# A change to a kernel

A Trainium2 kernel in raw Bass. Each change is traced through the code before it is run; then its result is given, and at the end why.

## The inputs

From the reference program:

~~~python
kernel_name = 'mk_hybrid_d4_jaxref_r8_7088c0'
~~~

The reference program's inputs, by name, type and shape:

~~~text
L0_attn_a_x: float32 [4, 512, 128]
L0_attn_a_c_attn_w: float32 [384, 128]
L0_attn_a_c_attn_b: float32 [384]
L0_attn_a_q2l_w: float32 [32, 8]
L0_attn_a_q2l_b: float32 [32]
L0_attn_a_kv2l_w: float32 [32, 8]
L0_attn_a_kv2l_b: float32 [32]
L0_attn_a_l2o_w: float32 [8, 32]
L0_attn_a_l2o_b: float32 [8]
L0_attn_a_wqk_w: float32 [32, 32]
L0_attn_a_wqk_b: float32 [32]
L0_attn_a_cproj_w: float32 [128, 128]
L0_attn_a_cproj_b: float32 [128]
L0_attn_b_w_qkv: float32 [384, 128]
L0_attn_b_w_fc: float32 [128, 128]
L0_attn_b_b_fc: float32 [128]
L0_attn_b_gamma: float32 [128]
L0_attn_b_beta: float32 [128]
L0_ffn_Wg: float32 [128, 8]
L0_ffn_W1: float32 [8, 128, 176]
L0_ffn_W2: float32 [8, 128, 176]
L0_ffn_W3: float32 [8, 176, 128]
L0_ffn_Ws1: float32 [128, 352]
L0_ffn_Ws2: float32 [128, 352]
L0_ffn_Ws3: float32 [352, 128]
L1_attn_a_norm_w: float32 [128]
L1_attn_a_a: float32 [16, 64, 64]
L1_attn_a_b: float32 [16, 8, 64]
L1_attn_a_c: float32 [16, 64, 8]
L1_attn_a_skip: float32 [16, 8]
L1_attn_a_w_out: float32 [128, 128]
L1_attn_a_b_out: float32 [128]
L1_attn_b_Wqkv: float32 [384, 128]
L1_attn_b_bqkv: float32 [384]
L1_attn_b_Wproj: float32 [128, 128]
L1_attn_b_bproj: float32 [128]
L1_attn_b_scale: float32 []
L1_ffn_router_weight: float32 [16, 128]
L1_ffn_e_bias: float32 [16]
L1_ffn_gate_w: float32 [16, 64, 128]
L1_ffn_up_w: float32 [16, 64, 128]
L1_ffn_down_w: float32 [16, 128, 64]
L1_ffn_sh_gate_w: float32 [128, 128]
L1_ffn_sh_up_w: float32 [128, 128]
L1_ffn_sh_down_w: float32 [128, 128]
L2_attn_a_in_proj_w: float32 [512, 128]
L2_attn_a_conv_w: float32 [256, 4]
L2_attn_a_conv_b: float32 [256]
L2_attn_a_x_proj_w: float32 [96, 256]
L2_attn_a_dt_proj_w: float32 [256, 64]
L2_attn_a_dt_proj_b: float32 [256]
L2_attn_a_A_log: float32 [256, 16]
L2_attn_a_D: float32 [256]
L2_attn_a_out_proj_w: float32 [128, 256]
L2_attn_b_in_proj_w: float32 [512, 128]
L2_attn_b_conv_w: float32 [256, 4]
L2_attn_b_conv_b: float32 [256]
L2_attn_b_x1_proj_w: float32 [40, 256]
L2_attn_b_dt1_proj_w: float32 [256, 8]
L2_attn_b_dt1_proj_b: float32 [256]
L2_attn_b_A1_log: float32 [256, 16]
L2_attn_b_D1: float32 [256]
L2_attn_b_x2_proj_w: float32 [40, 256]
L2_attn_b_dt2_proj_w: float32 [256, 8]
L2_attn_b_dt2_proj_b: float32 [256]
L2_attn_b_A2_log: float32 [256, 16]
L2_attn_b_D2: float32 [256]
L2_attn_b_out_proj_w: float32 [128, 256]
L2_ffn_w1_w: float32 [512, 128]
L2_ffn_w1_s: float32 [512]
L2_ffn_w2_w: float32 [512, 128]
L2_ffn_w2_s: float32 [512]
L2_ffn_h1_w: float32 [512, 512]
L2_ffn_h1_s: float32 [512]
L2_ffn_h2_w: float32 [512, 512]
L2_ffn_h2_s: float32 [512]
L2_ffn_w3_w: float32 [128, 512]
L2_ffn_w3_s: float32 [128]
L3_attn_a_Wq: float32 [256, 128]
L3_attn_a_Wk: float32 [256, 128]
L3_attn_a_Wv: float32 [256, 128]
L3_attn_a_Wo: float32 [128, 256]
L3_attn_b_Wk: float32 [128, 128]
L3_attn_b_Wv: float32 [128, 128]
L3_attn_b_Wr: float32 [128, 128]
L3_attn_b_Wo: float32 [128, 128]
L3_attn_b_time_decay: float32 [128]
L3_attn_b_time_first: float32 [128]
L3_ffn_phi_w: float32 [2048, 128]
L3_ffn_phi_b: float32 [2048]
L3_ffn_expert_w: float32 [64, 128, 128]
L3_ffn_expert_b: float32 [64, 128]
~~~

## The kernel

This version passes the check below. Parts that the changes do not touch are left out, as marked.

~~~python
from contextlib import ExitStack, contextmanager
import numpy as np
import concourse.bass as bass
from concourse import mybir
F32 = mybir.dt.float32
BF16 = mybir.dt.bfloat16
F16 = mybir.dt.float16
U32 = mybir.dt.uint32
ALU = mybir.AluOpType
ACT = mybir.ActivationFunctionType
AX = mybir.AxisListType
P = 128
BATCH, TIME = 4, 512
TOKENS = BATCH * TIME
CHUNK = 512
CHUNKS = TOKENS // CHUNK
# ... lines 17 to 21 left out
class Core:
    def __init__(self, nc):
        self.nc = nc
        self.count = 0
        self.spent = []
        self.fetch = None
@contextmanager
def stage(g, semaphores):
# ... lines 30 to 32 left out
    with ExitStack() as ctx:
        def sb(name, shape, dtype=F32):
            return ctx.enter_context(nc.sbuf_tensor(f"{name}_{n}", shape, dtype))
        sems = [nc.alloc_semaphore(f"{name}_{n}") for name in semaphores.split()]
        if g.spent:
            nc.clear_and_free_semaphores(g.spent)
        yield sb, sems
        g.spent = sems
def warm(nc, g, home, count):
    for _ in range(count):
        nc.tensor.matmul(home, g.ident_bf, g.bf_small[:, 0:CHUNK], start=True, stop=True)
def chunk(tensor, b):
    return tensor[:, bass.ds(b * CHUNK, CHUNK)]
def fixed(tensor, j):
# ... lines 47 to 54 stand in the diff
        if self.arrived:
            pe.wait_ge(self.arrived[c], 16)
        nc.tensor.matmul(self.centre[c], g.centre, fixed(g.resid, c), start=True, stop=True).then_inc(self.centred, 1)
    def mean_chunk(self, pe, c):
        nc, g = self.g.nc, self.g
        pe.wait_ge(self.squared, c + 1)
        if c >= 2:
            pe.wait_ge(self.logged, c - 1)
        nc.tensor.matmul(self.var[c % 2], g.mean_of, self.sq[:, c, :], start=True, stop=True).then_inc(self.var_ready, 1)
    def tensor(self, pe, first=0, last=CHUNKS):
        for c in range(first, last):
            if c == first:
                self.centre_chunk(pe, c)
            if c + 1 < last:
                self.centre_chunk(pe, c + 1)
            self.mean_chunk(pe, c)
    def scalar(self, act, first=0, last=CHUNKS):
        nc, g = self.g.nc, self.g
        def square(c):
            act.wait_ge(self.centred, c + 1)
            nc.scalar.activation(self.sq[:, c, :], self.centre[c], ACT.Square).then_inc(self.squared, 1)
        def invert(c):
            act.wait_ge(self.var_ready, c + 1)
            nc.scalar.activation(self.rstd[:, c, :], self.var[c % 2], ACT.Ln, bias=g.eps5).then_inc(self.logged, 1)
            act.wait_ge(self.logged, c + 1)
            nc.scalar.activation(self.rstd[:, c, :], self.rstd[:, c, :], ACT.Exp, scale=-0.5).then_inc(self.rstd_ready, 1)
        if first == 0:
            nc.scalar.preload_act_table_set("natural_log_exp_and_others")
        for c in range(first, last):
            if c == first:
                square(c)
            if c + 1 < last:
                square(c + 1)
            invert(c)
# ... lines 89 to 95 stand in the diff
    ITEMS = STEP * QT
    TURNS = CHUNKS * GROUPS
    RING, VALUES, FIRST = 12, 3, 1
    SCALE = LAT ** -0.5
    PARTS_DMA = 12 * 16
    MAXIMA = slice(96, 96 + 2 * STEP)
    with stage(g, InnerNorm.SEMAPHORES + " table_cast qkv_ready qkv_kept lat_ready turned roped qk_ready x_kept q1_kept k1_kept rest_ready k2_kept q2_kept low_kept "
                  "vlat_ready vl_kept v2_ready v_kept stacked0 stacked1 cleared score_ready max_ready maxt_ready hi_kept m_placed "
                  "st_ready exp_ready weighed logged inv_ready y_kept out_ready resid_done biased bounced_k bounced_q rows_set "
                  "max_twice sums_kept den_ready choice_made trimmed") as (sb, sems):
        (qkv_ready, qkv_kept, lat_ready, turned, roped, qk_ready, x_kept, q1_kept, k1_kept, rest_ready, k2_kept, q2_kept, low_kept,
         vlat_ready, vl_kept, v2_ready, v_kept, stacked0, stacked1, cleared, score_ready, max_ready, maxt_ready, hi_kept, m_placed,
         st_ready, exp_ready, weighed, logged, inv_ready, y_kept, out_ready, resid_done, biased, bounced_k, bounced_q, rows_set,
         max_twice, sums_kept, den_ready, choice_made, trimmed) = sems[7:]
        table_cast = sems[6]
        stacked, bounced = (stacked0, stacked1), (bounced_k, bounced_q)
        spread = nc.dram_tensor("a_spread", (GROUPS, 2, 3, P, CHUNK), BF16).ap()
# ... lines 113 to 135 left out
        norm = InnerNorm(g, sems[:6], bank[2:6], bank[0:2], pt[:, 0:CHUNKS, :], pt[:, CHUNKS:2 * CHUNKS, :], g.x_loaded)
# ... lines 137 to 147 left out
        with nc.Block() as block:
            @block.tensor
            def _(pe):
# ... lines 151 to 160 left out
                def latents(i, m):
# ... lines 162 to 170 left out
                    else:
                        pe.wait_ge(turned, m * 4 + 1)
# ... lines 173 to 175 left out
                    elif i:
                        pe.wait_ge(turned, m * 4 + 2)
                    nc.tensor.matmul(high(m), w[src + "_s"][:, at], qkv[:, i, :], start=True, stop=True).then_inc(lat_ready, 1)
                def queries(m):
                    pe.wait_ge(turned, m * 4 + 4)
                    pe.wait_ge(roped, m * 2 + 1)
                    nc.tensor.matmul(high(m), w["wqk"], qr[:, :], start=True, stop=True).then_inc(qk_ready, 1)
                def value_latents(m):
                    c, grp = m // GROUPS, m % GROUPS
                    pe.wait_ge(qkv_kept, c * 3 + 3)
                    pe.wait_ge(turned, m * 4 + 3)
# ... lines 187 to 281 left out
                for i in range(TURNS * ITEMS + 3):
                    m, n = i // ITEMS, i % ITEMS
                    ahead, nxt = m + 2 < TURNS, m + 1 < TURNS
                    third, turn = m + 3 < TURNS, (m + 3) % GROUPS == 0
# ... lines 286 to 326 left out
            def _(act):
# ... lines 328 to 379 left out
                for i in range(TURNS * ITEMS):
# ... lines 381 to 385 left out
                    nc.scalar.activation(pt[:, i % RING, kt * P:CHUNK], bank[i % 2][:, kt * P:CHUNK], ACT.Exp,
                                         scale=SCALE).then_inc(exp_ready, 1)
# ... lines 388 to 449 left out
            def _(dve):
                def rope(i, m):
# ... lines 452 to 454 left out
                    nc.vector.scalar_tensor_tensor(out=rc[:, :], in0=low(m), scalar=w[bias], in1=w["cos"],
                                                   op0=ALU.add, op1=ALU.mult).then_inc(turned, 1)
                    dve.wait_ge(lat_ready, m * 4 + 2 * i + 2)
                    nc.vector.scalar_tensor_tensor(out=rs[:, :], in0=high(m), scalar=w[bias + "_s"], in1=w["sin"],
                                                   op0=ALU.add, op1=ALU.mult).then_inc(turned, 1)
                    dve.wait_ge(turned, m * 4 + 2 * i + 2)
# ... lines 461 to 466 left out
                def left(i, m):
# ... lines 468 to 470 left out
                    nc.vector.tensor_tensor(rest[:, i, :], (kr, x)[i][:, :], (kp, qp)[i][:, m % 2, 0, :], ALU.subtract).then_inc(rest_ready, 1)
                def third(i, m):
# ... lines 473 to 475 left out
                    nc.vector.tensor_tensor((kp, qp)[i][:, m % 2, 2, :], rest[:, i, :], (kp, qp)[i][:, m % 2, 1, :],
                                            ALU.subtract).then_inc(low_kept, 1)
# ... lines 478 to 495 left out
                def place_maxima(m):
                    dve.wait_ge(hi_kept, m + 1)
                    nc.vector.scalar_tensor_tensor(out=qs1[MAXIMA, m % GROUPS, :, :],
# ... lines 499 to 501 left out
                                                   op0=ALU.mult, op1=ALU.subtract).then_inc(m_placed, 1)
# ... lines 503 to 510 left out
                dve.wait_ge(g.loaded["l0a"], 16)
# ... lines 512 to 529 left out
                dve.wait_ge(g.loaded["c32"], 16)
# ... lines 531 to 535 left out
                for m in range(TURNS):
                    ahead, nxt = m + 2 < TURNS, m + 1 < TURNS
                    further, turn = m + 3 < TURNS, (m + 3) % GROUPS == 0
# ... lines 539 to 569 left out
def chosen(nc, link, sb, name, values, pick, width):
    top = sb(f"{name}_top", [P, TILES, 8])
# ... lines 572 to 580 left out
    return top, rest
def linked(dve, step, between):
    count = [0]
    def link(ins):
        count[0] += 1
        ins.then_inc(step, 1)
        between(count[0])
        dve.wait_ge(step, count[0])
    def skip():
        count[0] += 1
    return link, skip
class TopTwoRouter:
# ... lines 593 to 598 stand in the diff
    def scalar(self, nc, act, step):
        act.wait_ge(step, 5)
        nc.scalar.activation(self.e[:], self.e[:], ACT.Exp).then_inc(step, 1)
    def vector(self, nc, dve, step, sb, scores, weights, between):
        link, skip = linked(dve, step, between)
        top, picked = chosen(nc, link, sb, "r_e", scores[:], 2, 8)
        den = sb("r_den", [P, TILES])
        wide = [P, TILES, 8]
        link(nc.vector.tensor_tensor(self.e[:], scores[:], top[:, :, 0:1].broadcast_to(wide), ALU.subtract))
        dve.wait_ge(step, 6)
        skip()
        link(nc.vector.tensor_tensor(picked[:], picked[:], self.e[:], ALU.mult))
        link(nc.vector.tensor_reduce(den[:], picked[:], AX.X, ALU.add))
        link(nc.vector.reciprocal(den[:], den[:]))
        return nc.vector.tensor_tensor(weights, picked[:], den[:].unsqueeze(2).broadcast_to(wide), ALU.mult)
class GroupedRouter:
# ... lines 615 to 620 stand in the diff
        self.g = g
    def scalar(self, nc, act, step):
        pass
    def vector(self, nc, dve, step, sb, scores, weights, between):
        link, _ = linked(dve, step, between)
        wide = [P, TILES, 16]
        biased = sb("r_biased", wide)
# ... lines 628 to 652 left out
        link(nc.vector.tensor_reduce(total[:], weights, AX.X, ALU.add))
        link(nc.vector.tensor_scalar(total[:], total[:], self.TINY, None, ALU.add))
        link(nc.vector.reciprocal(total[:], total[:]))
        link(nc.vector.tensor_scalar(total[:], total[:], self.SCALE, None, ALU.mult))
        return tt(weights, weights, total[:].unsqueeze(2).broadcast_to(wide), ALU.mult)
def gated_experts(g, router):
    nc, bank, w = g.nc, g.bank, g.w[router.pack]
    experts, LAG = router.experts, router.LAG
    order = router.shared + router.routed
    SHARED, ROUTED, EACH = len(router.shared), len(router.routed), len(order)
# ... lines 663 to 668 stand in the diff
        return [(0, cut - m * P, m * P // router.width), (cut - m * P, P, cut // router.width)]
# ... lines 670 to 683 stand in the diff
        flat = sb("r_flat", [P, CHUNK])
        router.e = sb("r_exp", [P, TILES, 8])
        with nc.Block() as block:
            @block.tensor
            def _(pe):
                def gate_up(i):
                    c, m = i // EACH, order[i % EACH]
                    if i < 2:
                        pe.wait_ge(norm.normed, 2 * i + 2)
                    elif i == 2:
# ... lines 694 to 705 stand in the diff
                    if k == 0 and c < 2:
                        pe.wait_ge(norm.logged, CHUNKS)
                    elif k == 0:
                        pe.wait_ge(resid_done, c - 1)
                    if k < SHARED:
                        pe.wait_ge(product_done, i + 1)
                    else:
                        pe.wait_ge(weighed, routed_before(i) + 1)
                    nc.tensor.matmul(bank[4 + c % 2], w["down"][:, m * P:(m + 1) * P], hid[:, i % RING, :],
                                     start=(k == 0), stop=(k == EACH - 1)).then_inc(down_done, 1)
                def logits():
                    for t in range(TILES):
                        if t % QT == 0:
                            pe.wait_ge(norm.normed, t // QT + 1)
                        mm = nc.tensor.matmul(LOGITS[:, t * experts:(t + 1) * experts], g.normed[:, t * P:(t + 1) * P],
                                              w["router"], start=True, stop=True)
                    mm.then_inc(logit_ready, 1)
                def turn():
                    pe.wait_ge(weight_ready, 1)
                    for t in range(TILES):
                        at = slice(32 * (t // QT), 32 * (t // QT) + 32)
                        mm = nc.tensor.matmul(TURNED[at, t % QT * P:(t % QT + 1) * P], weights[:, t, :], g.ident,
                                              start=True, stop=True)
                    mm.then_inc(turned, 1)
                norm.tensor(pe)
                pe.wait_ge(g.loaded[router.pack], 16)
                for i in range(ALL + LAG):
                    if i == router.LOGITS_AT:
# ... lines 734 to 751 stand in the diff
                        act.wait_ge(turned, 1)
                        nc.scalar.copy(flat[:, :], TURNED).then_inc(turn_kept, 1)
# ... lines 754 to 763 stand in the diff
                    dve.wait_ge(up_ready, i + 1)
# ... lines 765 to 772 stand in the diff
                    dve.wait_ge(product_done, i + 1)
                    nc.vector.tensor_tensor(hid[:, i % RING, :], hid[:, i % RING, :], share[:, n % SLOTS, :],
                                            ALU.mult).then_inc(weighed, 1)
                def add(c):
                    dve.wait_ge(down_done, (c + 1) * EACH)
                    nc.vector.tensor_tensor(fixed(g.resid, c), fixed(g.resid, c), bank[4 + c % 2], ALU.add).then_inc(resid_done, 1)
# ... lines 779 to 787 stand in the diff
                for i in range(sum(map(len, router.BESIDE.values())) + 1, ALL + LAG + 3):
                    if i < ALL:
                        product(i)
                    j = i - LAG + router.AHEAD
                    if 0 <= j < ALL and j % EACH >= SHARED:
                        weigh(j)
                    j = i - LAG - 2
                    if j >= 0 and j % EACH == EACH - 1:
                        add(j // EACH)
            @block.sync
            def _(sp):
                if g.fetch:
                    g.fetch(sp)
                sp.wait_ge(turn_kept, 1)
                sp.dma_start(wide.rearrange("c e t -> (c e) t"), flat[:, :]).then_inc(stored, 16)
                sp.wait_ge(stored, 16)
                for n in range(CHUNKS * ROUTED):
                    if n >= SLOTS:
                        sp.wait_ge(weighed, n - SLOTS + 1)
                    for low, high, e in pieces(router.routed[n % ROUTED]):
                        sp.dma_start(share[low:high, n % SLOTS, :], wide[n // ROUTED, e:e + 1, :].broadcast_to([high - low, CHUNK])
                                     ).then_inc(spread_in[n % SLOTS], 16)
# ... lines 810 to 813 left out
def plain_attention(g):
    nc, bank, w = g.nc, g.bank, g.w["l0b"]
    SCALE = P ** -0.5
    Q, K, V, H = bank[0], bank[1], bank[2], bank[3]
    with stage(g, InnerNorm.SEMAPHORES + " q_ready k_ready v_ready q_kept k_kept vsum_ready score_ready max_ready negated exp_ready "
                  "sum_inv row_ready diag_ready spread_ready fc_ready fc_kept scaled h_ready centred squared var_ready logged "
                  "rstd_ready normed resid_done") as (sb, sems):
        (q_ready, k_ready, v_ready, q_kept, k_kept, vsum_ready, score_ready, max_ready, negated, exp_ready, sum_inv, row_ready,
         diag_ready, spread_ready, fc_ready, fc_kept, scaled, h_ready, centred, squared, var_ready, logged, rstd_ready, normed,
         resid_done) = sems[6:]
        norm = InnerNorm(g, sems[:6], bank[0:4], bank[4:6], sb("n_sq", [P, CHUNKS, CHUNK]), sb("n_rs", [P, CHUNKS, CHUNK]))
# ... lines 825 to 834 left out
        part = sb("p_part", [P, CHUNK])
        h = sb("p_h", [P, CHUNK])
        sq = sb("p_sq", [P, CHUNK])
        rstd = sb("p_rstd", [P, CHUNK])
        t = sb("p_t", [P, CHUNK])
        with nc.Block() as block:
            @block.tensor
            def _(pe):
                def queries(b):
# ... lines 844 to 846 left out
                    if b >= 2:
                        pe.wait_ge(scaled, b - 1)
# ... lines 849 to 874 left out
                def spread(b):
# ... lines 876 to 880 left out
                def centre(b):
# ... lines 882 to 886 left out
                    nc.tensor.matmul(H, g.centre, h[:, :], start=True, stop=True).then_inc(centred, 1)
                def mean(b):
                    pe.wait_ge(squared, b + 1)
                    pe.wait_ge(fc_kept, min(b + 2, CHUNKS))
                    nc.tensor.matmul(V, g.mean_of, sq[:, :], start=True, stop=True).then_inc(var_ready, 1)
                norm.tensor(pe)
                pe.wait_ge(g.loaded["l0b"], 16)
# ... lines 894 to 914 left out
            def _(act):
                def log(b):
# ... lines 917 to 919 left out
                    nc.scalar.activation(rstd[:, :], V, ACT.Ln, bias=g.eps5).then_inc(logged, 1)
                def root(b):
                    act.wait_ge(logged, b + 1)
                    nc.scalar.activation(rstd[:, :], rstd[:, :], ACT.Exp, scale=-0.5).then_inc(rstd_ready, 1)
# ... lines 924 to 1003 left out
def recurrent_heads(g):
    nc, bank, w = g.nc, g.bank, g.w["l1a"]
    PAIRS, BLOCK = 8, 32
    GROUP = PAIRS // 2
    WIDTH = GROUP * BATCH
    BLOCKS, SPAN, RING = TIME // BLOCK, 128, 64
    RAISED, X_RAISED = 2.0 ** 15, 2.0 ** 12
    PRODUCTS = ((0, 0), (0, 1), (1, 0), (1, 1), (2, 0))
    ITEMS = PAIRS * len(PRODUCTS)
    with stage(g, InnerNorm.SEMAPHORES + " weights_bounded a1_kept a_split b_raised b1_kept b_rest b2_kept b_rest2 b3_kept b_spread "
# ... lines 1014 to 1026 left out
        sq = sb("h_sq", [P, TOKENS])
        rms = sb("h_rms", [P, TOKENS])
        xt = sb("h_xt", [P, TIME, BATCH])
        x_parts = sb("h_xparts", [P, 2, TIME, BATCH], F16)
# ... lines 1031 to 1034 left out
        norm = InnerNorm(g, sems[:6], bank[0:4], bank[4:6], early[:, 0], early[:, 1])
        def columns_of(blk, grp):
            return bank[2 * (blk % 2) + grp].rearrange("p (s c) -> p s c", c=WIDTH)
        with nc.Block() as block:
            @block.tensor
            def _(pe):
# ... lines 1041 to 1072 left out
                def advance(i, grp):
                    here = columns_of(i // BLOCK, grp)[:, i % BLOCK, :]
# ... lines 1075 to 1114 left out
            def _(act):
# ... lines 1116 to 1129 left out
                for i in range(TIME):
                    blk, s = divmod(i, BLOCK)
                    for grp in range(2):
                        if i:
                            act.wait_ge(drive[grp], i)
                        nc.scalar.activation(now[:, grp, :], columns_of(blk, grp)[:, s, :], ACT.Tanh,
                                             scale=RAISED ** -2).then_inc(state[grp], 1)
            @block.gpsimd
            def _(pool):
# ... lines 1139 to 1164 left out
                def cut_inputs(blk):
                    steps = slice(blk * BLOCK, (blk + 1) * BLOCK)
                    nc.gpsimd.tensor_copy(x_parts[:, 0, steps, :], xt[:, steps, :]).then_inc(x1_kept, 1)
                    pool.wait_ge(x1_kept, blk + 1)
                    nc.gpsimd.tensor_tensor(x_parts[:, 1, steps, :], xt[:, steps, :], x_parts[:, 0, steps, :], ALU.subtract).then_inc(x_split, 1)
# ... lines 1170 to 1175 left out
            def _(dve):
# ... lines 1177 to 1181 left out
                def scale(j):
# ... lines 1183 to 1228 left out
    nc, bank, w = g.nc, g.bank, g.w["l1b"]
# ... lines 1230 to 1236 left out
        norm = InnerNorm(g, sems[:6], bank[0:4], bank[4:6], sb("n_sq", [P, CHUNKS, CHUNK]), sb("n_rs", [P, CHUNKS, CHUNK]))
# ... lines 1238 to 1344 left out
                nc.vector.tensor_scalar(fall[:, :], w["scale"], -1.0, None, ALU.mult).then_inc(falls_ready, 1)
# ... lines 1346 to 1355 left out
                def add(b):
                    dve.wait_ge(out_ready, b + 1)
                    nc.vector.scalar_tensor_tensor(out=fixed(g.resid, b), in0=OUT, scalar=w["bproj"], in1=fixed(g.resid, b),
                                                   op0=ALU.add, op1=ALU.add).then_inc(resid_done, 1)
# ... lines 1360 to 1382 left out
def scans_and_dense(g):
    nc, bank = g.nc, g.bank
    one, two, ffn = g.w["l2a"], g.w["l2b"], g.w["l2f"]
    N, TAPS, HID = 16, 4, 4
    JOBS, TURNS = 2 * CHUNKS, 3 * CHUNKS
    STEPS, SLOTS = TURNS * N, 2 * N
    PRE, SPARE, PICK_C = bank[0], bank[2], bank[3]
# ... lines 1390 to 1393 left out
    FIRST = 3
# ... lines 1395 to 1435 left out
    def pre_rounds(t):
        found = {}
# ... lines 1438 to 1449 left out
        return sorted(found, key=found.get)
# ... lines 1451 to 1460 left out
    with stage(g, InnerNorm.SEMAPHORES + " tables_cast decay_ready negated through_ready minus_ready taps_ready turned_over conv_ready conv_kept z_there z_kept "
# ... lines 1462 to 1472 left out
        wide = nc.dram_tensor(f"s_wide_{g.count}", (TURNS, 32, CHUNK), F32).ap()
# ... lines 1474 to 1494 left out
        norm = InnerNorm(g, sems[:6], bank[4:8], bank[2:4], dbu[:, 0:4, 0, :], dbu[:, 0:4, 1, :])
# ... lines 1496 to 1513 left out
        def turned(q, half):
# ... lines 1515 to 1524 left out
        with nc.Block() as block:
            @block.tensor
            def _(pe):
# ... lines 1528 to 1601 left out
                def centre(j):
# ... lines 1603 to 1740 left out
                def tail_hidden(i, n):
                    home = (bank[1], bank[3], SPARE)[n % 3]
# ... lines 1743 to 1821 left out
            def _(act):
# ... lines 1823 to 1826 left out
                def decays(s, half):
# ... lines 1828 to 1838 left out
                    nc.scalar.activation(DECAYS[i % 3], delta[:, t % 2, half, :], ACT.Exp,
                                         scale=decay[:, a, half * N + n:half * N + n + 1]).then_inc(da_ready, 1)
# ... lines 1841 to 1852 left out
                def squash(ju, jz):
# ... lines 1854 to 1997 left out
                def tail_acts(i):
                    nc.scalar.preload_act_table_set("gelu_and_others")
                    for n in range(2 * HID):
                        act.wait_ge(t_act, 2 * HID * i + n + 1)
                        scale = ffn["sh1" if n < HID else "sh2"][:, n % HID:n % HID + 1]
                        nc.scalar.activation(tail_tile(n // HID, n % HID), (bank[1], bank[3], SPARE)[n % 3], ACT.Gelu,
                                             scale=scale).then_inc(t_acted, 1)
# ... lines 2005 to 2098 left out
            def _(dve):
# ... lines 2100 to 2122 left out
                def gate(j, half):
# ... lines 2124 to 2128 left out
                def add(j):
                    dve.wait_ge(pre_ready, pre_at[("out", j)] + 1)
                    x = fixed(g.resid, j % CHUNKS)
                    nc.vector.tensor_tensor(x, x, PRE, ALU.add).then_inc(pre_free, 1)
# ... lines 2133 to 2242 left out
def unit_attention(g):
    nc, bank, w = g.nc, g.bank, g.w["l3a"]
# ... lines 2245 to 2247 left out
    with stage(g, InnerNorm.SEMAPHORES + " proj_ready v_ready lowered exp_ready raised squared ss_ready rooted logged inv_ready unit_ready "
# ... lines 2249 to 2256 left out
        left = sb("u_left", [96, TOKENS])
        y = sb("u_y", [P, 2, 2, CHUNK])
        ORDER = (0, 2, 1, 3)
        norm = InnerNorm(g, sems[:6], (bank[6], bank[7], bank[0], bank[1]), bank[4:6], qk[:, 1, :, :], st)
# ... lines 2261 to 2263 left out
        with nc.Block() as block:
# ... lines 2265 to 2358 left out
            def _(act):
# ... lines 2360 to 2370 left out
                def invert(b, p):
                    if b >= CHUNKS:
                        return
                    part = e[:, 2 * p:2 * p + 2, :]
# ... lines 2375 to 2413 left out
            def _(pool):
                nc.gpsimd.memset(vw[:, :, :, :, HD:2 * HD], 1.0).then_inc(ones_set, 1)
                pool.wait_ge(g.loaded["l3f"], 16)
                whole, part = g.w["l3f"]["phi_b"], g.bias_parts
# ... lines 2418 to 2428 left out
            def _(dve):
# ... lines 2430 to 2442 left out
                def unit(b, p):
                    if b >= CHUNKS:
                        return
                    part = qk[:, b % 2, 2 * p:2 * p + 2, :]
# ... lines 2447 to 2477 left out
                def add(b):
                    dve.wait_ge(out_ready, b + 1)
                    nc.vector.tensor_tensor(fixed(g.resid, b), fixed(g.resid, b), bank[5], ALU.add).then_inc(resid_done, 1)
# ... lines 2481 to 2499 left out
def decayed_sum(g):
    nc, bank, w = g.nc, g.bank, g.w["l3b"]
    HOME = ((6, 7, 0), (1, 2, 3))
    with stage(g, InnerNorm.SEMAPHORES + " rate_ready decay_ready bonus_ready filled spread first_set proj_ready k_kept gate_ready kv_ready "
# ... lines 2504 to 2506 left out
        norm = InnerNorm(g, sems[:6], bank[0:4], bank[4:6], sb("n_sq", [P, CHUNKS, CHUNK]), sb("n_rs", [P, CHUNKS, CHUNK]))
# ... lines 2508 to 2512 left out
        gate = sb("w_gate", [P, 2, CHUNK])
# ... lines 2514 to 2581 left out
                def add(b):
                    dve.wait_ge(out_ready, b + 1)
                    nc.vector.tensor_tensor(fixed(g.resid, b), fixed(g.resid, b), bank[4 + b % 2], ALU.add).then_inc(resid_done, 1)
# ... lines 2585 to 2601 left out
def soft_experts(g):
    nc, bank, w = g.nc, g.bank, g.w["l3f"]
    SLOTS, EXPERTS, SLOT = 2048, 64, 32
# ... lines 2605 to 2609 left out
    with ExitStack() as ctx:
        yt = ctx.enter_context(nc.sbuf_tensor(f"x_yt_{g.count}", [P, STILES, P], F32))
        with stage(g, InnerNorm.SEMAPHORES + " turned xt_kept logit_ready max_ready lowered raw_kept exp_ready "
# ... lines 2613 to 2640 left out
            z, rstd = share[:, 0, :], share[:, 1, :]
# ... lines 2642 to 2644 left out
            def turn(n, q):
                return bank[LATE[q]] if n >= TILES - 2 else TURN
            def home(u):
# ... lines 2648 to 2654 left out
            def part(n, c):
                return shares(n)[:, c * CHUNK:(c + 1) * CHUNK]
            def most(n, c):
# ... lines 2658 to 2975 left out
def blocks(shape, places):
# ... lines 2977 to 3004 left out
def weight_parts(a):
# ... lines 3006 to 3032 left out
    def down(*ms):
# ... lines 3034 to 3089 left out
    of_expert = blocks((64, 2048), [(e, 32 * e, np.ones((1, 32))) for e in range(64)])
    parts["l3f"] = [("phi", a[n + "phi_w"].T), ("phi_b", blocks((96, 2048), [(r, 0, a[n + "phi_b"][None, :]) for r in (0, 32, 64)])), ("phi_bc", columns(a[n + "phi_b"])),
# ... lines 3092 to 3094 left out
def build(nc, args, places, first=0, last=99):
    g = Core(nc)
    with ExitStack() as ctx:
        def sb(name, shape, dtype=F32):
            return ctx.enter_context(nc.sbuf_tensor(name, shape, dtype))
        g.resid = sb("resid", [P, TOKENS])
        g.normed = sb("normed", [P, TOKENS])
        g.mark = sb("mark", [P, 1])[:, :]
        g.mark2 = sb("mark2", [P, 2])
# ... lines 3104 to 3110 stand in the diff
                tensors[k] = sb(f"w_{k}", [P, widths[k]])[:, :]
                g.w[k] = {name: tensors[k][0:r, o:o + c] for name, (r, o, c) in places[k].items()}
                g.loaded[k] = nc.alloc_semaphore(f"loaded_{k}")
        tensors = {}
        place_weights(("c32", "l2a"), sb)
        bf = sb("c_bf", [P, widths["cbf"] + widths["picks"]], BF16)
        cbf = {name: bf[0:r, o:o + c] for name, (r, o, c) in places["cbf"].items()}
        cbf |= {name: bf[0:r, widths["cbf"] + o:widths["cbf"] + o + c] for name, (r, o, c) in places["picks"].items()}
        c32 = g.w["c32"]
        g.ident_bf, g.before, g.ones3 = (cbf[n] for n in ("ident", "before", "ones3"))
        g.pick_c = cbf["pick_c"].rearrange("p (n m) -> p n m", m=P)
        (g.mean_of, g.ident, g.ones, g.causal, g.same8, g.same64, g.mod32, g.pair_of, g.iota, g.eps5, g.eps4, g.minus,
         g.one, g.eps6, g.is_rest, g.own_row, g.centre) = (
            c32[n] for n in ("mean_of", "ident", "ones", "causal", "same8", "same64", "mod32", "pair_of", "iota", "eps5",
                             "eps4", "minus", "one", "eps6", "is_rest", "own_row", "centre"))
        g.ones_row = g.ones[0:1, :]
# ... lines 3127 to 3131 left out
        g.loaded["l0a_first"] = nc.alloc_semaphore("loaded_l0a_first")
        g.bf_small = bf[:, 0:widths["cbf"]]
        g.pick_table = args["picks"]
        def fetch_of(ended, blocks):
            def fetch(sp):
                if g.fetch is None:
                    return
                for k in ended:
                    sp.wait_ge(g.loaded[k], 16)
                for k in blocks:
                    sp.dma_start(tensors[k], args[k]).then_inc(g.loaded[k], 16)
                g.fetch = None
            return fetch
        def load_first():
            few = places["c32"]["mean_of"][1] + P
            some = places["l0a"]["kv2l"][1] + 4 * P
            with nc.Block() as block:
                @block.sync
                def _(sp):
                    sp.dma_start(tensors["c32"][:, 0:few], args["c32"][:, 0:few]).then_inc(norms_loaded, 16)
                    sp.dma_start(fixed(g.resid, 0), fixed(args["x"], 0)).then_inc(g.x_loaded[0], 16)
                    sp.dma_start(tensors["l0a"][:, 0:some], args["l0a"][:, 0:some]).then_inc(g.loaded["l0a_first"], 16)
                    sp.dma_start(tensors["l0a"][:, some:], args["l0a"][:, some:]).then_inc(g.loaded["l0a"], 16)
                    for c in range(1, CHUNKS):
                        sp.dma_start(fixed(g.resid, c), fixed(args["x"], c)).then_inc(g.x_loaded[c], 16)
                    sp.dma_start(g.wide, args["cbf"]).then_inc(g.table_loaded, 16)
                    sp.dma_start(tensors["c32"][:, few:], args["c32"][:, few:]).then_inc(g.loaded["c32"], 16)
                    for k in ("l2a",):
                        sp.dma_start(tensors[k], args[k]).then_inc(g.loaded[k], 16)
# ... lines 3161 to 3174 left out
        for part, blocks in ((slice(0, 1), ("l0a",)), (slice(1, 4), ("l0f", "l0b")),
                             (slice(4, 8), ("l1a", "l1f", "l1b")),
                             (slice(8, 9), ("l2f", "l2b")), (slice(9, 13), ("l3a", "l3f", "l3b"))):
            if "l0f" in blocks:
                place_weights(["l1a"], lambda name, shape: longer.enter_context(nc.sbuf_tensor(name, shape, F32)))
            with ExitStack() as turn:
                place_weights([k for k in blocks if k not in tensors],
                              lambda name, shape: turn.enter_context(nc.sbuf_tensor(name, shape, F32)))
                if "l0a" in blocks:
                    g.wide = turn.enter_context(nc.sbuf_tensor("c_wide", [P, widths["cbf"]], F32))[:, :]
                    load_first()
# ... lines 3186 to 3191 stand in the diff
                    if first <= i < last:
                        layer(g)
            if "l1a" in blocks:
                longer.close()
        out_stored = nc.alloc_semaphore("out_stored")
        with nc.Block() as block:
            @block.sync
            def _(sp):
                for k in ended:
                    sp.wait_ge(g.loaded[k], 16)
# ... lines 3202 to 3205 left out
class Banks:
    def __init__(self, psum):
        self.psum = psum
    def __getitem__(self, at):
        return self.psum[:, at[0], at[1]]
def packed(inputs):
    cbf, picks, c32 = constants()
    every = {"c32": c32, "cbf": cbf, "picks": picks} | weight_parts(inputs)
    arrays, places = {}, {}
    for k, parts in every.items():
        rows, o, places[k] = [], 0, {}
# ... lines 3217 to 3222 left out
def kernel(**inputs):
# ... lines 3224 to 3228 left out
    arrays, places = packed(inputs)
# ... lines 3230 to 3240 left out
~~~

## The check

Each version is built for the chip and then run in the instruction-level simulator with its race detector on. The run must end, and the outputs must be finite and agree with the reference within bounds. A version can fail by a data race, a semaphore race, a deadlock, NaN or inf, wrong values, a read of memory that it has not written, or a refusal by the build. The simulator fills memory that was never written with NaN and refuses most reads of bytes that still belong to an earlier tile.

## Change 1, to the kernel above

~~~diff
--- before.py
+++ after.py
@@ -47,8 +47,8 @@
     return tensor[:, j * CHUNK:(j + 1) * CHUNK]
 class InnerNorm:
     SEMAPHORES = "n_centred n_squared n_var n_logged n_rstd n_normed"
-    def __init__(self, g, sems, centre, var, sq, rstd, arrived=None):
-        self.g, self.centre, self.var, self.sq, self.rstd, self.arrived = g, centre, var, sq, rstd, arrived
+    def __init__(self, g, sems, centre, var, sq, rstd, arrived=None, raised=None):
+        self.g, self.centre, self.var, self.sq, self.rstd, self.arrived, self.raised = g, centre, var, sq, rstd, arrived, raised
         self.centred, self.squared, self.var_ready, self.logged, self.rstd_ready, self.normed = sems
     def centre_chunk(self, pe, c):
         nc, g = self.g.nc, self.g
@@ -89,7 +89,11 @@
     def vector(self, dve, c):
         nc, g = self.g.nc, self.g
         dve.wait_ge(self.rstd_ready, c + 1)
-        nc.vector.tensor_tensor(fixed(g.normed, c), self.centre[c], self.rstd[:, c, :], ALU.mult).then_inc(self.normed, 1)
+        if self.raised:
+            nc.vector.scalar_tensor_tensor(out=fixed(g.normed, c), in0=self.centre[c], scalar=self.raised, in1=self.rstd[:, c, :],
+                                           op0=ALU.mult, op1=ALU.mult).then_inc(self.normed, 1)
+        else:
+            nc.vector.tensor_tensor(fixed(g.normed, c), self.centre[c], self.rstd[:, c, :], ALU.mult).then_inc(self.normed, 1)
 def latent_attention(g):
     nc, bank, w = g.nc, g.bank, g.w["l0a"]
     HEADS, HD, LAT, GROUPS, STEP = 16, 8, 32, 4, 4
@@ -593,6 +597,8 @@
     pack, squash, experts = "l0f", ACT.Copy, 8
     shared, routed, width = (11, 12, 13), tuple(range(11)), 176
     LAG, AHEAD, LOGITS_AT, SQUASH_AT, EXP_AT, TURN_AT, KEEP_AT = 15, 2, 1, 1, 5, 9, 9
+    TURN_MOST_AT, TOP_AT, SPREAD_MOST_AT, SCALE_AT, CUT_AT = 4, 1, 6, 2, (7, 8, 11)
+    WEIGHTS_EARLY = False
     BESIDE = {2: (1,), 4: (2,), 5: (3, 4), 9: (5,)}
     def __init__(self, g):
         self.g = g
@@ -615,6 +621,8 @@
     pack, squash, experts = "l1f", ACT.Sigmoid, 16
     shared, routed, width = (8,), tuple(range(8)), 64
     LAG, AHEAD, LOGITS_AT, SQUASH_AT, EXP_AT, TURN_AT, KEEP_AT = 24, 2, 1, 1, None, 17, 17
+    TURN_MOST_AT, TOP_AT, SPREAD_MOST_AT, SCALE_AT, CUT_AT = 1, 0, 2, 1, (2, 3, 5)
+    WEIGHTS_EARLY = True
     BESIDE = {n: (k + 1,) for k, n in enumerate((3, 6, 8, 9, 10, 12, 13, 14, 15, 17, 18, 19, 20, 21, 22))}
     SCALE, TINY = 2.5, 1e-20
     def __init__(self, g):
@@ -663,6 +671,17 @@
     ALL = CHUNKS * EACH
     RING, SLOTS, PIECES = LAG + 3, 12, 2 * 16
     LOGITS, TURNED = bank[6], bank[7]
+    X_RAISED = 2.0 ** 12
+    CUT_FROM, SOON, PARTS_RING = EACH, 4, 6
+    COLS = w["down"].shape[1]
+    cut, scale = g.cut[router.pack], g.cut_scale[router.pack]
+    most, inverse, raising, lowering, both_scale, out_scale = (scale[:, k:k + 1] for k in range(6))
+    W_RAISED, H_RAISED, SMALLEST = 2.0 ** 14, 0.5, 1e-9
+    MATRICES = 2
+    makes_cuts = router.pack not in g.cuts_made
+    g.cuts_made.add(router.pack)
+    def cut_of(part, matrix, m):
+        return cut[:, part, matrix * COLS + m * P:matrix * COLS + (m + 1) * P]
     def pieces(m):
         edges = [k * router.width for k in range(experts) if m * P < k * router.width < (m + 1) * P]
         cut = edges[0] if edges else m * P + P // 2
@@ -670,14 +689,21 @@
     def routed_before(i):
         return i // EACH * ROUTED + max(0, i % EACH - SHARED)
     with stage(g, InnerNorm.SEMAPHORES + " gate_ready up_ready gated product_done weighed down_done resid_done cleared logit_ready "
-                  "score_kept step weight_ready turned turn_kept stored " + " ".join(f"spread{k}" for k in range(SLOTS))) as (sb, sems):
+                  "score_kept step weight_ready turned turn_kept stored found_most x1_kept x_cut most_kept most_turned top_kept most_spread scaled "
+                  "scales_ready hi_made raised lo_made " + " ".join(f"spread{k}" for k in range(SLOTS))) as (sb, sems):
         (gate_ready, up_ready, gated, product_done, weighed, down_done, resid_done, cleared, logit_ready, score_kept, step,
-         weight_ready, turned, turn_kept, stored) = sems[6:21]
-        spread_in = sems[21:]
+         weight_ready, turned, turn_kept, stored, found_most, x1_kept, x_cut, most_kept, most_turned, top_kept, most_spread, scaled,
+         scales_ready, hi_made, raised, lo_made) = sems[6:33]
+        spread_in = sems[33:]
         wide = nc.dram_tensor(f"f_wide_{g.count}", (CHUNKS, 32, CHUNK), F32).ap()
         gate = sb("f_gate", [P, 2, CHUNK])
         hid = sb("f_hid", [P, RING, CHUNK])
-        norm = InnerNorm(g, sems[:6], bank[0:4], bank[4:6], hid[:, RING - 2 * CHUNKS:RING - CHUNKS, :], hid[:, RING - CHUNKS:RING, :])
+        norm = InnerNorm(g, sems[:6], bank[0:4], bank[4:6], hid[:, RING - 2 * CHUNKS:RING - CHUNKS, :], hid[:, RING - CHUNKS:RING, :],
+                         raised=X_RAISED)
+        x_parts = sb("f_xparts", [P, 2, TOKENS], F16)
+        left = sb("f_left", [P, PARTS_RING * CHUNK])
+        top = sb("f_top", [1, 1])
+        found = sb("f_found", [P, 3])
         share = sb("f_share", [P, SLOTS, CHUNK])
         scores = sb("r_scores", [P, TILES, experts])
         weights = sb("r_weights", [P, TILES, 32])
@@ -694,12 +720,33 @@
                         pe.wait_ge(norm.normed, CHUNKS)
                     if i >= 2:
                         pe.wait_ge(gated, i - 1)
+                    if i >= CUT_FROM:
+                        if i % EACH == 0:
+                            pe.wait_ge(x_cut, c)
+                        if makes_cuts and i == CUT_FROM:
+                            pe.wait_ge(lo_made, 1)
+                        three_products(bank[i % 2 * 2], 0, m, c).then_inc(gate_ready, 1)
+                        pe.wait_ge(product_done, i - 1)
+                        if makes_cuts and i == CUT_FROM:
+                            pe.wait_ge(lo_made, 2)
+                        three_products(bank[i % 2 * 2 + 1], 1, m, c).then_inc(up_ready, 1)
+                        return
                     nc.tensor.matmul(bank[i % 2 * 2], w["gate"][:, m * P:(m + 1) * P], fixed(g.normed, c),
                                      start=True, stop=True).then_inc(gate_ready, 1)
                     if i >= 2:
                         pe.wait_ge(product_done, i - 1)
                     nc.tensor.matmul(bank[i % 2 * 2 + 1], w["up"][:, m * P:(m + 1) * P], fixed(g.normed, c),
                                      start=True, stop=True).then_inc(up_ready, 1)
+                def three_products(home, matrix, m, c):
+                    nc.tensor.matmul(home, cut_of(0, matrix, m), fixed(x_parts[:, 0, :], c), start=True, stop=False)
+                    nc.tensor.matmul(home, cut_of(0, matrix, m), fixed(x_parts[:, 1, :], c), start=False, stop=False)
+                    return nc.tensor.matmul(home, cut_of(1, matrix, m), fixed(x_parts[:, 0, :], c), start=False, stop=True)
+                def turn_most():
+                    pe.wait_ge(most_kept, 1)
+                    nc.tensor.matmul(LOGITS[0:1, CHUNK - P:CHUNK], most, g.ident, start=True, stop=True).then_inc(most_turned, 1)
+                def spread_most():
+                    pe.wait_ge(top_kept, 1)
+                    nc.tensor.matmul(LOGITS[:, CHUNK - P - 1:CHUNK - P], g.ones_row, top[:, :], start=True, stop=True).then_inc(most_spread, 1)
                 def down(i):
                     c, k = i // EACH, i % EACH
                     m = order[k]
@@ -734,18 +781,27 @@
                         logits()
                     if i == router.TURN_AT:
                         turn()
+                    if makes_cuts and i == router.TURN_MOST_AT:
+                        turn_most()
+                    if makes_cuts and i == router.SPREAD_MOST_AT:
+                        spread_most()
                     if i < ALL:
                         gate_up(i)
                     if i >= LAG:
                         down(i - LAG)
             @block.scalar
             def _(act):
+                def make_hi(matrix):
+                    if matrix == 0:
+                        act.wait_ge(scales_ready, 1)
+                    nc.scalar.activation(cut[:, 0, matrix * COLS:(matrix + 1) * COLS], w[("gate", "up", "down")[matrix]], ACT.Copy,
+                                         scale=raising).then_inc(hi_made, 1)
                 norm.scalar(act)
                 for i in range(ALL):
                     if i == router.SQUASH_AT:
                         act.wait_ge(logit_ready, 1)
                         nc.scalar.activation(scores[:], LOGITS[:, 0:TILES * experts].rearrange("p (t e) -> p t e", e=experts),
-                                             router.squash).then_inc(score_kept, 1)
+                                             router.squash, scale=1.0 / X_RAISED).then_inc(score_kept, 1)
                     if i == router.EXP_AT:
                         router.scalar(nc, act, step)
                     if i == router.KEEP_AT:
@@ -754,10 +810,35 @@
                     act.wait_ge(gate_ready, i + 1)
                     if i >= 2:
                         act.wait_ge(product_done, i - 1)
-                    nc.scalar.activation(gate[:, i % 2, :], bank[i % 2 * 2], ACT.Silu).then_inc(gated, 1)
+                    nc.scalar.activation(gate[:, i % 2, :], bank[i % 2 * 2], ACT.Silu,
+                                         scale=inverse if i >= CUT_FROM else 1.0 / X_RAISED).then_inc(gated, 1)
+                    if makes_cuts and i in router.CUT_AT[0:2]:
+                        make_hi(router.CUT_AT.index(i))
             @block.gpsimd
             def _(pool):
+                def cut_inputs(c):
+                    pool.wait_ge(norm.normed, c + 1)
+                    nc.gpsimd.tensor_copy(fixed(x_parts[:, 0, :], c), fixed(g.normed, c)).then_inc(x1_kept, 1)
+                    pool.wait_ge(x1_kept, c)
+                    nc.gpsimd.tensor_tensor(fixed(x_parts[:, 1, :], c), fixed(g.normed, c), fixed(x_parts[:, 0, :], c), ALU.subtract).then_inc(x_cut, 1)
+                def make_lo(matrix):
+                    kind = ("gate", "up", "down")[matrix]
+                    if matrix == 0:
+                        pool.wait_ge(scales_ready, 1)
+                    else:
+                        pool.wait_ge(lo_made, matrix)
+                    nc.gpsimd.tensor_scalar(left[:, 0:COLS], w[kind], raising, None, ALU.mult).then_inc(raised, 1)
+                    pool.wait_ge(raised, matrix + 1)
+                    pool.wait_ge(hi_made, matrix + 1)
+                    here = slice(matrix * COLS, (matrix + 1) * COLS)
+                    nc.gpsimd.tensor_tensor(cut[:, 1, here], left[:, 0:COLS], cut[:, 0, here], ALU.subtract).then_inc(lo_made, 1)
                 nc.gpsimd.memset(weights[:], 0.0).then_inc(cleared, 1)
+                cut_inputs(1)
+                if makes_cuts:
+                    make_lo(0)
+                    make_lo(1)
+                cut_inputs(2)
+                cut_inputs(3)
             @block.vector
             def _(dve):
                 def product(i):
@@ -765,8 +846,30 @@
                     dve.wait_ge(gated, i + 1)
                     if i >= RING:
                         dve.wait_ge(down_done, i - RING + 1)
-                    nc.vector.tensor_tensor(hid[:, i % RING, :], gate[:, i % 2, :], bank[i % 2 * 2 + 1],
-                                            ALU.mult).then_inc(product_done, 1)
+                    nc.vector.scalar_tensor_tensor(out=hid[:, i % RING, :], in0=bank[i % 2 * 2 + 1],
+                                                   scalar=inverse if i >= CUT_FROM else 1.0 / X_RAISED,
+                                                   in1=gate[:, i % 2, :], op0=ALU.mult, op1=ALU.mult).then_inc(product_done, 1)
+                    if makes_cuts and i == router.TOP_AT:
+                        dve.wait_ge(most_turned, 1)
+                        nc.vector.tensor_reduce(top[:, :], LOGITS[0:1, CHUNK - P:CHUNK], AX.X, ALU.max).then_inc(top_kept, 1)
+                    if makes_cuts and i == router.SCALE_AT:
+                        make_scales()
+                def find_most(matrix):
+                    if matrix == 0:
+                        dve.wait_ge(g.loaded[router.pack], 16)
+                    nc.vector.tensor_reduce(found[:, matrix:matrix + 1], w[("gate", "up", "down")[matrix]], AX.X, ALU.max,
+                                            apply_absolute_value=True).then_inc(found_most, 1)
+                def keep_most():
+                    dve.wait_ge(found_most, MATRICES)
+                    nc.vector.tensor_reduce(most, found[:, 0:MATRICES], AX.X, ALU.max).then_inc(most_kept, 1)
+                def make_scales():
+                    dve.wait_ge(most_spread, 1)
+                    nc.vector.tensor_scalar(most, LOGITS[:, CHUNK - P - 1:CHUNK - P], SMALLEST, None, ALU.max).then_inc(scaled, 1)
+                    dve.wait_ge(scaled, 1)
+                    nc.vector.reciprocal(lowering, most).then_inc(scaled, 1)
+                    nc.vector.tensor_scalar(inverse, most, 1.0 / (W_RAISED * X_RAISED), None, ALU.mult)
+                    dve.wait_ge(scaled, 2)
+                    nc.vector.tensor_scalar(raising, lowering, W_RAISED, None, ALU.mult).then_inc(scales_ready, 1)
                 def weigh(i):
                     n = routed_before(i)
                     dve.wait_ge(spread_in[n % SLOTS], (n // SLOTS + 1) * PIECES)
@@ -779,9 +882,19 @@
                 def between(n):
                     for i in router.BESIDE.get(n, ()):
                         product(i)
+                if makes_cuts and router.WEIGHTS_EARLY:
+                    for matrix in range(MATRICES):
+                        find_most(matrix)
+                    keep_most()
                 for c in range(CHUNKS):
                     norm.vector(dve, c)
+                if makes_cuts and not router.WEIGHTS_EARLY:
+                    find_most(0)
                 product(0)
+                if makes_cuts and not router.WEIGHTS_EARLY:
+                    for matrix in range(1, MATRICES):
+                        find_most(matrix)
+                    keep_most()
                 dve.wait_ge(score_kept, 1)
                 dve.wait_ge(cleared, 1)
                 router.vector(nc, dve, step, sb, scores, weights[:, :, 0:experts], between).then_inc(weight_ready, 1)
@@ -3104,7 +3217,7 @@
         psum = ctx.enter_context(nc.psum_tensor("psum", [P, 8, CHUNK], F32))
         g.bank = [psum[:, i, :] for i in range(8)]
         g.banks = Banks(psum)
-        g.loaded, g.w = {}, {}
+        g.loaded, g.w, g.cut, g.cut_scale, g.cuts_made = {}, {}, {}, {}, set()
         widths = {k: sum(c for _, _, c in v.values()) for k, v in places.items()}
         def place_weights(blocks, sb):
             for k in blocks:
@@ -3186,6 +3299,11 @@
                 else:
                     g.fetch = fetch_of(ended, blocks + ("l1a",) if "l0f" in blocks else [k for k in blocks if k != "l1a"])
                 ended = blocks
+                for k in blocks:
+                    if "gate" in places[k]:
+                        wide = 2 * places[k]["gate"][2]
+                        g.cut[k] = turn.enter_context(nc.sbuf_tensor(f"cut_{k}", [P, 2, wide], F16))
+                        g.cut_scale[k] = turn.enter_context(nc.sbuf_tensor(f"scale_{k}", [P, 8], F32))
                 if "l3f" in blocks:
                     g.bias_parts = turn.enter_context(nc.sbuf_tensor("bias_parts", [96, 2048], BF16))
                 for i, layer in list(enumerate(layers))[part]:
~~~

### Trace

**Step 1. Inventory.**
- `InnerNorm` gains `raised`. `vector` then uses `scalar_tensor_tensor` with the scalar 4096 into `g.normed`.
- Both routers gain `TURN_MOST_AT, TOP_AT, SPREAD_MOST_AT, SCALE_AT, CUT_AT` and `WEIGHTS_EARLY`.
- `gated_experts` gains constants, `cut_of`, `makes_cuts`, 12 semaphores, and the tiles `x_parts`, `left`, `top`, `found`.
- Tensor engine: `three_products` for `i >= CUT_FROM`, plus `turn_most` and `spread_most` into bank 6.
- Scalar engine: `make_hi`, a scale on the squash, a scale on Silu.
- GpSimd: `cut_inputs` and `make_lo`.
- Vector engine: `product` rewritten; `find_most`, `keep_most` and `make_scales` added, with waits inside `product`.
- `build`: `g.cut` and `g.cut_scale` are allocated per weight block that has "gate".

**Step 2. Scaling.** Chunk 0 uses `g.normed` raised by 4096. Silu and `product` each apply `1.0 / X_RAISED`, and so does the squash. For later chunks, `raising` is 16384/most and `inverse` is most/(16384·4096). These cancel. A norm over 128 values is at most about 11.3, and times 4096 that is about 46,300, which is below the fp16 limit. The arithmetic closes.

**Step 3. Operands.** The new `product` reads one PSUM tensor (`bank[i % 2 * 2 + 1]`), one SBUF tensor and a `[P,1]` fp32 scalar. One PSUM tensor input is what VectorE may take. GpSimd touches only `g.normed`, `x_parts`, `w`, `left` and `cut`, all SBUF. `left[:, 0:COLS]` needs 1792 of 3072 columns in the larger case. Legal.

**Step 4. Semaphore unpacking.** The old slice `sems[6:21]` held 15 names. The new one adds found_most, x1_kept, x_cut, most_kept, most_turned, top_kept, most_spread, scaled, scales_ready, hi_made, raised and lo_made, which is 12, giving `sems[6:33]`. The spread semaphores start at 33. The count agrees.

**Step 5. GpSimd waits.** `cut_inputs(1)` waits normed 2, increments `x1_kept` to 1 and waits 1. Then `make_lo(0)` waits `scales_ready` 1 and `hi_made` 1, and `make_lo(1)` waits `lo_made` 1 and `hi_made` 2. `cut_inputs(2)` waits `x1_kept` 2 and `cut_inputs(3)` waits 3. The tensor engine asks for `x_cut` 1, 2, 3 at c = 1, 2, 3. These are consistent, provided `scales_ready` arrives. That depends on `make_scales`.

**Step 6. l0f handshake, first half.** Here EACH is 14 and `makes_cuts` is true on the pack's first use. `TURN_MOST_AT` = 4, `TOP_AT` = 1, `SPREAD_MOST_AT` = 6, `SCALE_AT` = 2. On the vector queue the order is `product(0)`, the `find_most` and `keep_most` work, then the router with `BESIDE = {2: (1,), 4: (2,), 5: (3, 4), 9: (5,)}`.

Can `product(1)` pass its wait on `most_turned`? It increments `product_done` to 2 before waiting. The tensor engine must reach the top of i = 4, so it must issue `gate_up(3)`, whose up matmul waits `product_done` ≥ 2. That is met. `gated` ≥ 2 comes from silu(1). Then `turn_most` waits `most_kept`, which was queued before the router. So `top_kept` is reached.

**Step 7. l0f handshake, second half.** After link 4, `between(4)` runs `product(2)`. It raises `product_done` to 3, and then `i == router.SCALE_AT` calls `make_scales()`, which begins `dve.wait_ge(most_spread, 1)`. The next products, 3 and 4, come only in `between(5)`, later on the same in-order vector program.

Who raises `most_spread`? Only `spread_most`, called at the top of i = 6 in the tensor loop. The tensor program before that:
- i = 4: up matmul waits `product_done` ≥ 3. Met by `product(2)`.
- i = 5: gate matmul waits `gated` ≥ 4. silu(3) needs `gate_ready` 4 and `product_done` ≥ 2, both met.
- i = 5: the up matmul is preceded by `pe.wait_ge(product_done, i - 1)`, that is ≥ 4. The fourth increment belongs to `product(3)`.

So the tensor engine stands in `gate_up(5)` awaiting `product(3)`. The vector engine stands in `make_scales` after `product(2)`, awaiting a matmul queued behind `gate_up(5)`. Neither can move.

**Step 8. Could anything break the cycle?** `product_done` is incremented only in `product`, and `weigh` uses `weighed`. Does the router reach `product(3)` by another path? The only calls are `product(0)`, `between`, and the final loop, which starts at `sum(map(len, BESIDE.values())) + 1` = 6. No. Is the `i >= CUT_FROM` branch taken at i = 5? CUT_FROM is 14, so the old path with the same `i - 1` wait applies. `down` starts at i = 15 and plays no part. The scalar engine ends up waiting too, at `step` 5 or for later products. The cycle is closed on every schedule.

**Step 9. The same handshake for l1f.** Its values are 1, 0, 2, 1. `make_scales` after `product(1)` needs the tensor engine at i = 2, and `gate_up(1)` carries no `product_done` wait. No cycle there.

Bank 6 is less safe, however. At i = 1, `logits()` is followed at once by `turn_most`, which waits only `most_kept`; that is raised early. Meanwhile the scalar squash, released by `logit_ready`, reads `LOGITS[:, 0:256]`. The column ranges differ, but bank and quadrant are shared. The Trainium skill's PSUM page makes a TensorE write against a ScalarE read in one bank and quadrant a collision, even on disjoint columns. No wait orders the pair. The vector reduce for `top` has the same problem against the squash. In l0f these are ordered, because `gated` ≥ 2 in `gate_up(3)` covers the squash.

**Step 10. `inverse` without an increment.** It is written before `raising`, whose increment leads through `lo_made` and `gate_ready` to both later readers. VectorE is a strict FIFO, per the skill's PSUM page, and this is a smaller doubt than the two above.

**Step 11. Space.** The growth in l0f is mainly 14,336 bytes for `cut`, 8,192 for `x_parts` and 12,288 for `left` per partition. The widths of the constants and weight packs are left out, so no total can be formed.

**Step 12. Weighing.** The l0f block (part `slice(1, 4)`) precedes l1f in the layer order, and its cycle does not depend on timing: `most_spread` is needed before `product(3)`, while `spread_most` sits behind a matmul that needs `product(3)`. The bank 6 overlap in l1f comes later. The forecast is a hang in the first l0f expert layer. The main residue of doubt is a space refusal that cannot be seen.

Verdict before the run: it deadlocks (chance of passing: 3 in 100).

### Result

The version deadlocked.

~~~text
DeadlockException: Deadlock detected!
simulate(): machine quiescent with 47 timeline(s) still parked — deadlock:
  core 0 I-5534: parked on SemWait { wait: SyncWait { sync_type: semaphore, id: 173, ant_name: Some("product_done_2"), wait_mode: sem_ge_imm, wait_value: Some(4), wait_reg: None }, receive_overhead_ns: 29 }
  core 0 I-6086: parked on SemWait { wait: SyncWait { sync_type: semaphore, id: 180, ant_name: Some("step_2"), wait_mode: sem_ge_imm, wait_value: Some(5), wait_reg: None }, receive_overhead_ns: 8 }
  core 0 I-6253: parked on SemWait { wait: SyncWait { sync_type: semaphore, id: 193, ant_name: Some("scales_ready_2"), wait_mode: sem_ge_imm, wait_value: Some(1), wait_reg: None }, receive_overhead_ns: 35 }
[cut]
~~~

## Trying a fix

Steps 6 to 8 hold: I-5534, parked on `product_done_2` ≥ 4, is the up matmul of `gate_up(5)`; `step_2` and `scales_ready_2` follow. `SPREAD_MOST_AT` must be 5. Step 9's bank 6 overlap needs `score_kept` before `turn_most`; step 10's `inverse` gets a count. The message is cut.

~~~diff
--- before.py
+++ after.py
@@ -598,5 +598,5 @@
     shared, routed, width = (11, 12, 13), tuple(range(11)), 176
     LAG, AHEAD, LOGITS_AT, SQUASH_AT, EXP_AT, TURN_AT, KEEP_AT = 15, 2, 1, 1, 5, 9, 9
-    TURN_MOST_AT, TOP_AT, SPREAD_MOST_AT, SCALE_AT, CUT_AT = 4, 1, 6, 2, (7, 8, 11)
+    TURN_MOST_AT, TOP_AT, SPREAD_MOST_AT, SCALE_AT, CUT_AT = 4, 1, 5, 2, (7, 8, 11)
     WEIGHTS_EARLY = False
     BESIDE = {2: (1,), 4: (2,), 5: (3, 4), 9: (5,)}
@@ -744,4 +744,5 @@
                 def turn_most():
                     pe.wait_ge(most_kept, 1)
+                    pe.wait_ge(score_kept, 1)
                     nc.tensor.matmul(LOGITS[0:1, CHUNK - P:CHUNK], most, g.ident, start=True, stop=True).then_inc(most_turned, 1)
                 def spread_most():
@@ -868,6 +869,6 @@
                     dve.wait_ge(scaled, 1)
                     nc.vector.reciprocal(lowering, most).then_inc(scaled, 1)
-                    nc.vector.tensor_scalar(inverse, most, 1.0 / (W_RAISED * X_RAISED), None, ALU.mult)
-                    dve.wait_ge(scaled, 2)
+                    nc.vector.tensor_scalar(inverse, most, 1.0 / (W_RAISED * X_RAISED), None, ALU.mult).then_inc(scaled, 1)
+                    dve.wait_ge(scaled, 3)
                     nc.vector.tensor_scalar(raising, lowering, W_RAISED, None, ALU.mult).then_inc(scales_ready, 1)
                 def weigh(i):
~~~

At the top of i = 5 the tensor engine has needed only `product_done` 3 and `gated` 3, both available while `make_scales` waits. The squash needs only logits issued before `turn_most`, so the `score_kept` wait closes no cycle. The three increments of `scaled` match its last wait. No space is added. The remaining risk is a fault hidden behind the deadlock, in the fp16 cuts or in left-out lines; a pass is likely. Chance of passing: 82 in 100.

The patched version passed the check.

The run confirms that the l0f cycle is gone. It tests neither the bank 6 wait nor the count on `inverse` alone, and the patched version was not run on a chip. The patch cures the deadlock. It gives up the overlap of `turn_most` with the squash, and makes `raising` wait for `inverse`.

"must be 5" is false: 4, or `SCALE_AT` = 3, also breaks the cycle. "has needed only `product_done` 3 and `gated` 3" omits, among others, `most_kept` and `score_kept`, both raised before the vector engine enters the router; `spread_most` itself needs `top_kept`, raised in `product(1)`. "needs only logits" omits silu(0), queued ahead of the squash and free to run.

## Why change 1 failed

The rule is from the code: a wait must not need an increment queued behind itself. Before the change the vector engine waited for no `most_spread`, so `product(3)` was never held behind `spread_most`; its own wait on `up_ready` needs only `gate_up(3)`, which does not need `product(3)`. A chip would hang too: the Trainium skill's page on debugging hangs names an unsatisfiable set of semaphore waits as a cause (not run).

The trace in hindsight. The forecast was right, and step 7 decided it.

Step 3 is false in "GpSimd touches only `g.normed`, `x_parts`, `w`, `left` and `cut`": it also clears `weights` by memset and reads `raising` from the scale tile. Both are SBUF, so its conclusion stands. Its `[P,1]` scalar for `product` holds only for `i >= CUT_FROM`; before that the scalar is the immediate `1.0 / X_RAISED`.

Step 6 misorders the vector queue: in l0f `find_most(0)` comes before `product(0)`, and only `find_most(1)` and `keep_most` follow it. All of them still precede the router, so its conclusion stands.

Step 9's second fault, the bank 6 overlap of `turn_most` and the squash in l1f, was never reached by the failing run. The patched version lacks it: `pe.wait_ge(score_kept, 1)` now precedes the matmul, and the `top` reduce follows that matmul. Step 11 rested on left-out lines; the run reached the simulator, so this version was not refused for space.

To carry over. When a handshake between two in-order engine programs is inserted, list every wait the answering engine must pass before the reply, follow each to the engine that raises it, and check that none needs an increment queued behind the asker's wait.
